# A change to a kernel

A Trainium2 kernel in raw Bass. Each change is traced through the code before it is run; then its result is given, and at the end why.

## The inputs

From the reference program:

~~~python
kernel_name = 'mk_perceiver_d1_seqx_r2_9a9e29'
~~~

The reference program's inputs, by name, type and shape:

~~~text
x: float32 [16, 64, 512]
ctx_1024: float32 [16, 1601, 512]
L0_xattn_Wq: float32 [512, 512]
L0_xattn_bq: float32 [512]
L0_xattn_Wk: float32 [512, 512]
L0_xattn_bk: float32 [512]
L0_xattn_Wv: float32 [512, 512]
L0_xattn_bv: float32 [512]
L0_attn_c_attn_w: float32 [1536, 512]
L0_attn_c_attn_b: float32 [1536]
L0_attn_q2l_w: float32 [32, 32]
L0_attn_q2l_b: float32 [32]
L0_attn_kv2l_w: float32 [32, 32]
L0_attn_kv2l_b: float32 [32]
L0_attn_l2o_w: float32 [32, 32]
L0_attn_l2o_b: float32 [32]
L0_attn_wqk_w: float32 [32, 32]
L0_attn_wqk_b: float32 [32]
L0_attn_cproj_w: float32 [512, 512]
L0_attn_cproj_b: float32 [512]
L0_ffn_W1: float32 [2048, 512]
L0_ffn_b1: float32 [2048]
L0_ffn_W2: float32 [512, 2048]
L0_ffn_b2: float32 [512]
~~~

## The kernel

This version passes the check below. Parts that the changes do not touch are left out, as marked.

~~~python
from collections import namedtuple
from contextlib import ExitStack
import numpy as np
from concourse import mybir
ALU = mybir.AluOpType
ACT = mybir.ActivationFunctionType
F32 = mybir.dt.float32
BF16 = mybir.dt.bfloat16
F8 = mybir.dt.float8e4
AX_X = mybir.AxisListType.X
P = 128
B, T, D = 16, 64, 512
S = 1601
PAIR = 2
NP = B // PAIR
KC = D // P
H, HD = 16, 32
GH = P // HD
F = 4 * D
FT = S // P
REM = S - FT * P
NT = FT + 1
GT = 2
NG = FT // GT + 1
LOADS = [(0, 4), (4, 8), (8, 12), (12, 13)]
SCALAR_GROUPS = (0, 2, 3, 4, 5, 6)
XSCALE = float(D) ** -0.5
ASCALE = float(HD) ** -0.5
EPS = 1e-5
QB = 127.0
ROUND = 12582912.0
NEG = -1e30
FfnBuffers = namedtuple("FfnBuffers", "hidden hq hq_t xq xq_t")
def group_tiles(g):
    return list(range(GT * g, min(GT * g + GT, NT)))
def group_cols(g):
    return GT * P if g < NG - 1 else REM
def rows_of(t):
    return P if t < FT else REM
def build(nc, x, ctx, xWq, xbq, xWk, xbk, xWv, xbv, caw, cab, q2lw, q2lb, kv2lw, kv2lb,
          l2ow, l2ob, wqkw, wqkb, cpw, cpb, W1, b1, W2, b2, ident_in, rope_in, mask_in, out):
# ... lines 42 to 45 left out
    with ExitStack() as stack:
        def sb(name, shape, dt=F32):
            return stack.enter_context(nc.sbuf_tensor(name, shape, dt))
        signals = {}
        def sem(name):
            if name not in signals:
                signals[name] = stack.enter_context(nc.semaphore(name))
            return signals[name]
        def nth(pair, per, k):
            return pair * per + (k + 1)
        ctx_nat = sb("ctx_nat", [P, PAIR, NT, D])
        ctx_t = sb("ctx_t", [P, PAIR * 2 * KC * GT * P])
# ... lines 58 to 81 left out
        blat_row = sb("blat_row", [P, 3 * D])
        bv_row = sb("bv_row", [P, D])
        bout_row = sb("bout_row", [P, D])
        b2_row = sb("b2_row", [P, D])
        kb_row = sb("kb_row", [P, D])
        mask = sb("mask", [P, T])
        ident = sb("ident", [P, P])
        ident_b = sb("ident_b", [P, P], BF16)
        rope = sb("rope", [P, 2, HD])
        small = sb("small", [P, 128])
        psum = stack.enter_context(nc.psum_tensor("psum", [P, 8, 512], F32))
        banks = [psum[:, n, :] for n in range(8)]
        tr_banks, s_banks, d_banks = banks[0:4], banks[4:6], banks[6:8]
        v_bank = tr_banks[3]
        def ctx_t_of(b, g):
            w = KC * GT * P
            at = (b * 2 + g % 2) * w
            return ctx_t[:, at:at + w].rearrange("p (k s) -> p k s", k=KC)
        p_t = ctx_t[:, 0:NT * P].rearrange("p (j q) -> p j q", j=NT)
        y_n = scores[:, 0:D]
        y_t = xn_t
        q_lat, k_lat, rope_tmp = arena_a[:, 0:D], arena_a[:, D:2 * D], arena_a[:, 2 * D:4 * D]
        att = arena_a[:, 0:H * T].rearrange("p (h k) -> p h k", h=H)
        att_two = arena_a[:, 0:H * T].rearrange("p (m k) -> p m k", k=2 * T)
        k_bd = arena_b[:, :].rearrange("p (c g k) -> p c g k", c=KC, g=GH)
        att_t = arena_b[:, 0:H // 2 * P].rearrange("p (m q) -> p m q", m=H // 2)
        q_rt = x1n_t
        def ffn_buffers(c):
            free = ctx_nat[:, :, :, :].rearrange("p b j d -> p (b j d)")
            first, second = (arena_a, arena_b) if c else (free[:, 0:F], free[:, F:2 * F])
            bf = second[:, 0:F].bitcast(BF16)
            return FfnBuffers(hidden=first[:, 0:F], hq=bf[:, 0:F], hq_t=bf[:, F:2 * F].rearrange("p (k q) -> p k q", q=P),
                              xq=bf[:, F:F + D], xq_t=bf[:, F + D:F + 2 * D].rearrange("p (k q) -> p k q", k=KC))
        ya_t = qf_t
        def flat_(t):
            return t[:, :, :].rearrange("p k n -> p (k n)")
        def col(n, w=1):
            return small[:, n:n + w]
        ln_cols = {1: 0, 2: 16, 3: 32}
        c_dot, m_grp, m_row, m_neg, e_bias, e_sum, e_rec = 48, 49, 56, 57, 58, 59, 60
        h_max, h_am, h_rec, h_rs, h_sc, x_am, x_rec, x_rs, x_sc = 61, 65, 66, 67, 68, 69, 70, 71, 72
        a_neg, a_sum = 73, 89
        q_bias, bqbk, half, wqkb_col, w1s, w2s = 105, 109, 110, 111, 112, 113
        t1, t1n, t2, t2n = 114, 115, 116, 117
        slots = [ctx_nat[:, :, :, :].rearrange("p b j d -> p (b j d)")[:, n * 2048:(n + 1) * 2048] for n in range(6)]
        slots += [ctx_t[:, n * 2048:(n + 1) * 2048] for n in range(2)]
        slots = [s.rearrange("p (k n) -> p k n", k=KC) for s in slots]
        bd_nat = arena_a[:, 0:4 * P].rearrange("p (m n) -> p m n", m=4)
        bd_t = arena_a[:, 4 * P:6 * P].rearrange("p (m n) -> p m n", m=2)
        bk_wide = arena_a[:, 6 * P:10 * P].rearrange("p (k n) -> p k n", k=KC)
        l2ob_wide = arena_a[:, 10 * P:11 * P]
        cab_wide = scores[:, 0:3 * KC * P].rearrange("p (k n) -> p k n", k=3 * KC)
        ones = x2n[:, P:2 * P]
        cols_in = x2n[:, 0:32]
        lat_rows = x2n[:, 32:96]
        cpb_row = y_out
        cp_t = arena_b[:, :].rearrange("p (k n) -> p k n", k=KC)
        abs_sum = x2n[:, 2 * P:2 * P + 16]
        abs_tot = x2n[:, 2 * P + 16:2 * P + 18]
        wsc = x2n[:, 2 * P + 18:2 * P + 22]
        abs_junk = x1n[:, :].bitcast(BF16)
        stages = [arena_a, arena_b]
        neg_part = [x2[:, :].bitcast(BF16), y_out[:, :].bitcast(BF16)]
        tern = [v_bd[:, 0, :, :, :].rearrange("p m e l -> p (m e l)").bitcast(BF16), flat_(qf_t).bitcast(BF16), flat_(x1n_t).bitcast(BF16), x1n[:, :].bitcast(BF16)]
        WQ, WK, WV, CP, CA = 0, 1, 2, 3, 4
        slot_of = [6, 7, 0, 3, 4, 2, 5] + [1, 6, 7, 1, 6, 7, 1, 6]
        blocks = [xWq, xWk, xWv, cpw] + [caw[r * D:(r + 1) * D, :] for r in range(3)]
        blocks += [W1[n * D:(n + 1) * D, :] for n in range(4)]
        blocks += [W2[:, n * D:(n + 1) * D] for n in range(4)]
        FFN0 = 7
        made = [("fold", m) for m in range(KC)] + [("kb", 0), ("cols", 0)]
        made += [("wv", k) for k in range(KC)] + [("cp", k) for k in range(KC)] + [("bd", 0)]
        made += [("lat", n) for n in range(3 * KC)] + [("blat", r) for r in range(3)]
        made += [("wout", c) for c in range(KC)] + [("bout", 0)]
        PIECES = 16
        def evac_engine(u):
            return {"bd": 0, "cols": 1, "kb": 0, "blat": 1, "bout": 1}.get(made[u][0], u % 2)
        def made_count(name, n):
            u = made.index((name, n))
            return sum(evac_engine(v) == evac_engine(u) for v in range(u + 1))
        pro_full = [sem("pro_full_act"), sem("pro_full_dve")]
        pro_free = [sem("pro_free_act"), sem("pro_free_dve")]
        totals = [sum(evac_engine(u) == e for u in range(len(made))) for e in (0, 1)]
        def wait_made(eng, name, n):
            u = made.index((name, n))
            eng.wait_ge(pro_free[evac_engine(u)], made_count(name, n))
        tail_uses = ["f_xqt"] + [f"f_h{n}" for n in range(4)] + ["a_xt", "f_hqt0", "f_hqt1", "f_o",
                     "a_q", "a_k", "a_qt", "a_kt", "a_qf"] + [f"a_s{n}" for n in range(2)] + [
                     f"a_pt{n}" for n in range(2)] + ["a_y", "a_o"]
        last_uses = ["a_xt", "a_q", "a_k", "f_xqt"] + [f"f_h{n}" for n in range(4)] + [
            "a_qt", "a_kt", "a_qf", "a_s0", "a_s1", "f_hqt0", "f_hqt1", "f_o", "a_pt0", "a_pt1", "a_y", "a_o"]
        def tail_bank(name):
            return d_banks[tail_uses.index(name) % 2]
        def flat(t):
            return t[:, :, :].rearrange("p k n -> p (k n)")
        def made_dst(kind, n):
            if kind == "fold":
                return wqk_fold[:, n, :]
            if kind == "kb":
                return kb_row[:, :]
            if kind == "wv":
                return wv_t[:, n, :]
            if kind == "cp":
                return cp_t[:, n, :]
            if kind == "lat":
                return wlat_t[:, n % KC, (n // KC) * D:(n // KC + 1) * D]
            if kind == "wout":
                return wout_t[:, n, :]
            raise AssertionError(kind)
        def tern_dst(n):
            blk, part = divmod(n, 2)
            if blk < 4:
                at = blk * D + part * D // 2
                return w1_t[:, :, at:at + D // 2]
            return w2_t[:, (blk - 4) * 4:(blk - 3) * 4, part * D // 2:(part + 1) * D // 2]
        def tern_bank(n):
            return d_banks[n % 2].bitcast(BF16).rearrange("p (m n) -> p m n", m=KC)
        def copy_group(eng, b, g):
            w = len(group_tiles(g))
            r = rows_of(group_tiles(g)[-1])
            at = psum[:, 2 * b:2 * b + w, :].rearrange("p t (k s) -> p k t s", k=KC)[:, :, :, 0:r]
            to = ctx_t_of(b, g)[:, :, :].rearrange("p k (t s) -> p k t s", s=P)[:, :, 0:w, 0:r]
            if w == 1:
                at, to = at[:, :, 0, :], to[:, :, 0, :]
            return eng.activation(to, at, ACT.Copy) if eng is nc.scalar else eng.tensor_copy(to, at)
        def copy_keys(eng, g):
            r = slice(g * HD, (g + 1) * HD)
            to, at = k_bd[r, :, g, :], tail_bank("a_kt")[r, :].rearrange("p (k q) -> p k q", k=KC)
            return eng.activation(to, at, ACT.Copy) if eng is nc.scalar else eng.tensor_copy(to, at)
        def copy_probs(eng, n):
            t0, t1_ = 4 * n, min(4 * n + 4, NT)
            r = rows_of(t1_ - 1)
            to = p_t[0:r, t0:t1_, :].rearrange("p j q -> p (j q)")
            at = tr_banks[n][0:r, 0:(t1_ - t0) * P]
            return eng.activation(to, at, ACT.Copy) if eng is nc.scalar else eng.tensor_copy(to, at)
        block = stack.enter_context(nc.Block())
        @block.sync
        def _(sp):
            def load_block(n):
                sp.dma_start(slots[slot_of[n]], blocks[n].rearrange("(k p) n -> p k n", p=P)).then_inc(sem(f"slot_in{slot_of[n]}"), 16)
            def load_ctx_of(i, q, b):
                t0, t1_ = LOADS[q]
                if q < len(LOADS) - 1:
                    sp.dma_start(ctx_nat[:, b, t0:t1_, :], ctx_full[i, b, :, t0:t1_, :]).then_inc(sem(f"ctx_in{q}"), 16)
                else:
                    sp.dma_start(ctx_nat[0:REM, b, t0, :], ctx_rest[i, b]).then_inc(sem(f"ctx_in{q}"), 16)
            def load_ctx(i, q):
                for b in range(PAIR):
                    load_ctx_of(i, q, b)
            for k in range(KC):
                for n in (WQ, WK):
                    sp.dma_start(slots[slot_of[n]][:, k, :], blocks[n][k * P:(k + 1) * P, :]).then_inc(sem(f"fold_in{k}"), 16)
            sp.dma_start(x_in[:, :], x_pairs[0]).then_inc(sem("x_in"), 16)
            for n in range(WV, FFN0 + 1):
                load_block(n)
            wait_made(sp, "fold", KC - 1)
            wait_made(sp, "kb", 0)
            load_block(FFN0 + 1)
            wait_made(sp, "cols", 0)
            load_block(FFN0 + 2)
            wait_made(sp, "wv", KC - 1)
            wait_made(sp, "wv", KC - 2)
            load_ctx_of(0, 0, 0)
            for n in range(3, 8):
                sp.wait_ge(sem("abs_sum"), 2 * (n - 2))
                load_block(FFN0 + n)
                if n == 4:
                    wait_made(sp, "lat", KC - 1)
                    wait_made(sp, "lat", KC - 2)
                    load_ctx_of(0, 0, 1)
            wait_made(sp, "lat", 3 * KC - 1)
            wait_made(sp, "lat", 3 * KC - 2)
            load_ctx_of(0, 1, 1)
            sp.wait_ge(sem("abs_sum"), 14)
            load_ctx_of(0, 1, 0)
            wait_made(sp, "bout", 0)
            wait_made(sp, "wout", KC - 1)
            wait_made(sp, "wout", KC - 2)
            sp.sem_inc(sem("stored"), 16)
            def load_x(i):
                sp.wait_ge(sem("c_xn"), i + 1)
                sp.wait_ge(sem("c_xb"), i + 1)
                sp.dma_start(x_in[:, :], x_pairs[i + 1]).then_inc(sem("x_in"), 16)
            for n in range(8):
                if n == 2:
                    load_ctx(0, 2)
                    load_ctx(0, 3)
                    load_x(0)
                if n >= 2:
                    sp.wait_ge(sem("tern_made"), 2 * (n - 1))
                sp.dma_start(stages[n % 2][:, :].rearrange("p (k n) -> p k n", k=KC),
                             blocks[FFN0 + n].rearrange("(k p) n -> p k n", p=P)).then_inc(sem(f"stage_in{n % 2}"), 16)
            def body(i, c, a, f):
                if c is True:
                    load_x(i)
                if f:
                    sp.wait_ge(sem("f_o_free"), i - 1)
                    sp.dma_start(out_pairs[i - 2], y_out[:, :]).then_inc(sem("stored"), 16)
                if c and c != "last":
                    for q in range(len(LOADS)):
                        sp.wait_ge(sem(f"c_pv{q}"), i + 1)
                        load_ctx(i + 1, q)
            body(0, "first", False, False)
            body(1, True, True, False)
            with sp.Fori(2, NP - 1) as i:
                body(i, True, True, True)
            body(NP - 1, "last", True, True)
            body(NP, False, True, True)
            body(NP + 1, False, False, True)
            sp.wait_ge(sem("stored"), 16 * (NP + 1))
        @block.gpsimd
        def _(pool):
            nc.gpsimd.memset(arena_a[:, 0:4 * P], 0.0).then_inc(sem("bd_zero"), 1)
            nc.gpsimd.memset(ones, 1.0).then_inc(sem("ones"), 1)
            nc.gpsimd.memset(col(half), -0.5).then_inc(sem("half"), 1)
            pool.wait_ge(sem("bd_zero"), 1)
            for m, w in enumerate((q2lw, kv2lw, wqkw, l2ow)):
                for g in range(GH):
                    pool.dma_start(bd_nat[g * HD:(g + 1) * HD, m, g * HD:(g + 1) * HD], w).then_inc(sem("bd_in"), 16)
            pool.wait_ge(sem("half"), 1)
            def rsqrt(n, value):
                pool.wait_ge(sem(f"ln{n}_var"), value)
                nc.gpsimd.tensor_tensor(col(ln_cols[n] + 9), col(ln_cols[n] + 8), col(half), ALU.pow).then_inc(sem(f"ln{n}_rstd"), 1)
            rsqrt(1, 1)
            def body(i, c, a, f):
                if a and not f and c:
                    pool.wait_ge(sem("tern_turned"), PIECES)
                    nc.gpsimd.memset(v_bd[:, :, :, :, :], 0.0).then_inc(sem("v_zero"), 1)
                if a and not c:
                    rsqrt(2, i)
                    pool.wait_ge(sem("a_y"), i - 1)
                    nc.gpsimd.memset(arena_b[:, :], 0.0).then_inc(sem("a_zero"), 1)
                    pool.wait_ge(sem("c_x1n"), i)
                    nc.gpsimd.tensor_tensor(x1[:, :], x1[:, :], bout_row[:, :], ALU.add).then_inc(sem("c_x1b"), 1)
                    rsqrt(3, i - 1)
                    pool.wait_ge(sem("a_x2n"), i - 1)
                    nc.gpsimd.tensor_tensor(x2[:, :], x2[:, :], b2_row[:, :], ALU.add).then_inc(sem("a_x2b"), 1)
                    return
                if f:
                    rsqrt(3, i - 1)
                if a:
                    rsqrt(2, i)
                if f:
                    pool.wait_ge(sem("a_x2n"), i - 1)
                    nc.gpsimd.tensor_tensor(x2[:, :], x2[:, :], b2_row[:, :], ALU.add).then_inc(sem("a_x2b"), 1)
                if a:
                    pool.wait_ge(sem("c_x1n"), i)
                    nc.gpsimd.tensor_tensor(x1[:, :], x1[:, :], bout_row[:, :], ALU.add).then_inc(sem("c_x1b"), 1)
                if c:
                    if c != "first":
                        pool.wait_ge(sem("c_x1"), i)
                    else:
                        pool.wait_ge(sem("rows_in"), 16 * 8)
                    pool.wait_ge(sem("c_xn"), i + 1)
                    nc.gpsimd.tensor_tensor(xb[:, :], x_in[:, :], bv_row[:, :], ALU.add).then_inc(sem("c_xb"), 1)
                    if c != "last":
                        rsqrt(1, i + 2)
                if a:
                    if f:
                        pool.wait_ge(sem("f_o"), i - 1)
                    else:
                        pool.wait_ge(sem("tern_made"), PIECES)
                    pool.sem_inc(sem("pool_passed"), 1)
                    nc.gpsimd.memset(arena_b[:, :], 0.0).then_inc(sem("a_zero"), 1)
            body(0, "first", False, False)
            body(1, True, True, False)
            with pool.Fori(2, NP - 1) as i:
# ... lines 349 to 353 left out
        def _(pe):
            def transposes(bank, src, width):
                for n in range(width // P):
                    mm = nc.tensor.transpose(bank[:, n * P:(n + 1) * P], src(n), ident[:, :])
                return mm
            def product(bank, lhs, rhs, k=KC):
                for n in range(k):
                    mm = nc.tensor.matmul(bank, lhs(n), rhs(n), start=(n == 0), stop=(n == k - 1))
                return mm
            def staged(n):
                return slots[slot_of[n]]
            def loaded(n):
                pe.wait_ge(sem(f"slot_in{slot_of[n]}"), 16)
            for u, (kind, n) in enumerate(made):
                bank = banks[u % 8]
# ... lines 369 to 390 left out
                elif kind in ("wv", "cp"):
                    if kind == "wv" and n == 0:
                        pe.wait_ge(sem("ident_in"), 16)
                        pe.wait_ge(sem("ident_b"), 1)
                    s = WV if kind == "wv" else CP
                    loaded(s)
                    mm = transposes(bank, lambda v: staged(s)[:, v, n * P:(n + 1) * P], D)
                elif kind == "lat":
                    r, m = divmod(n, KC)
                    loaded(CA + r)
# ... lines 401 to 404 left out
                elif kind == "blat":
                    pe.wait_ge(sem("wide"), 1)
                    for c in range(KC):
                        mm = nc.tensor.matmul(bank[:, c * P:(c + 1) * P], cab_wide[:, n * KC + c, :],
                                              bd_t[:, min(n, 1), :], start=True, stop=True)
                elif kind == "wout":
                    wait_made(pe, "cp", KC - 1)
                    wait_made(pe, "cp", KC - 2)
                    mm = nc.tensor.matmul(bank[:, :], bd_nat[:, 3, :], cp_t[:, n, :], start=True, stop=True)
                elif kind == "bout":
                    mm = product(bank[:, :], lambda k: l2ob_wide, lambda k: cp_t[:, k, :])
                mm.then_inc(pro_full[evac_engine(u)], 1)
            for e in (0, 1):
                pe.wait_ge(pro_free[e], totals[e])
            def body(i, c, a, f):
                def claim(name):
                    n = tail_uses.index(name)
                    order = last_uses if a and not c else tail_uses
                    before = [u for u in order[:order.index(name)]
                              if tail_uses.index(u) % 2 == n % 2 and (a if u[0] == "a" else f)]
                    if before:
                        last = before[-1]
# ... lines 427 to 431 left out
                        elif last[:3] == "a_s":
                            pe.wait_ge(sem("a_s_free"), nth(i - 1, 2, int(last[3])))
                        else:
                            pe.wait_ge(sem(last + "_free"), i - 1 if last[0] == "f" else i)
                    return tail_bank(name)
                def tern_turn(count=1):
                    for _ in range(count if c == "first" else 0):
                        n = next(pieces)
                        pe.wait_ge(sem("tern_made"), n + 1)
# ... lines 441 to 448 left out
                def ctx_transposes(g):
                    if not c:
                        return
                    for b in range(PAIR):
                        if g > 0:
                            pe.wait_ge(sem(f"c_ctxt_{b}"), nth(i, NG, g - 1))
                        for t in group_tiles(g):
                            if b == 0:
                                for q, (t0, _) in enumerate(LOADS):
                                    if t == t0:
                                        pe.wait_ge(sem(f"ctx_in{q}"), (i + 1) * 32)
                            r = rows_of(t)
                            bank = tr_banks[2 * b + t % GT]
                            for k in range(KC):
                                mm = nc.tensor.transpose(bank[:, k * P:k * P + r], ctx_nat[0:r, b, t, k * P:(k + 1) * P],
                                                         ident[0:r, 0:r])
                        mm.then_inc(sem(f"c_tr_{b}"), 1)
# ... lines 466 to 480 left out
                def c_xnt():
                    pe.wait_ge(sem("c_xn"), i + 1)
                    if c != "first":
                        pe.wait_ge(sem("c_x1"), i)
                    transposes(s_banks[1], lambda k: xn[:, k * P:(k + 1) * P], D).then_inc(sem("c_xt"), 1)
                def c_query():
                    pe.wait_ge(sem("c_xt_free"), i + 1)
                    for m in range(KC):
                        mm = product(s_banks[0][:, m * P:(m + 1) * P], lambda k: wqk_fold[:, k, m * P:(m + 1) * P],
                                     lambda k: xn_t[:, k, :])
                    mm.then_inc(sem("c_q"), 1)
# ... lines 492 to 512 left out
                def c_yt():
                    pe.wait_ge(sem("c_yn"), i + 1)
                    transposes(tr_banks[0], lambda k: y_n[:, k * P:(k + 1) * P], D).then_inc(sem("c_yt"), 1)
                def c_wv():
                    pe.wait_ge(sem("c_yt_free"), i + 1)
                    product(s_banks[1][:, :], lambda k: y_t[:, k, :], lambda k: wv_t[:, k, :]).then_inc(sem("c_o"), 1)
                def f_xqt():
                    bank = claim("f_xqt")[:, :].bitcast(BF16)
                    pe.wait_ge(sem("a_xq"), i - 1)
                    for k in range(KC):
                        mm = nc.tensor.transpose(bank[:, k * P:(k + 1) * P], buf.xq[:, k * P:(k + 1) * P], ident_b[:, :])
                    mm.then_inc(sem("f_xqt"), 1)
                def f_hidden():
                    pe.wait_ge(sem("f_xqt_free"), i - 1)
                    for n in range(4):
                        bank = claim(f"f_h{n}")
                        pe.sem_inc(sem("pe_passed"), 1)
                        product(bank[:, :], lambda k: buf.xq_t[:, k, :],
                                lambda k: w1_t[:, k, n * D:(n + 1) * D]).then_inc(sem("f_h"), 1)
                def f_hqt():
                    pe.wait_ge(sem("f_hq"), i - 1)
                    for n in range(2):
                        bank = claim(f"f_hqt{n}")[:, :].bitcast(BF16)
                        for k in range(8):
                            at = (8 * n + k) * P
                            mm = nc.tensor.transpose(bank[:, k * P:(k + 1) * P], buf.hq[:, at:at + P], ident_b[:, :])
                        mm.then_inc(sem(f"f_hqt{n}"), 1)
                def f_o():
                    bank = claim("f_o")
                    for n in range(2):
                        pe.wait_ge(sem(f"f_hqt{n}_free"), i - 1)
                    pe.sem_inc(sem("pe_passed"), 1)
                    product(bank[:, :], lambda k: buf.hq_t[:, k, :], lambda k: w2_t[:, k, :], F // P).then_inc(sem("f_o"), 1)
                def a_xt():
                    bank = claim("a_xt")
                    pe.wait_ge(sem("c_x1n"), i)
                    transposes(bank, lambda k: x1n[:, k * P:(k + 1) * P], D).then_inc(sem("a_xt"), 1)
                def a_lat(name, r):
                    bank = claim(name)
                    pe.wait_ge(sem("a_xt_free"), i)
                    product(bank[:, :], lambda k: x1n_t[:, k, :],
                            lambda k: wlat_t[:, k, r * D:(r + 1) * D]).then_inc(sem(name), 1)
# ... lines 555 to 565 left out
                def a_turn(name, src):
                    bank = claim(name)
                    pe.wait_ge(sem("a_rope"), i)
                    transposes(bank, lambda k: src[:, k * P:(k + 1) * P], D).then_inc(sem(name), 1)
                def a_qf():
                    bank = claim("a_qf")
                    pe.wait_ge(sem("a_qt_free"), i)
                    for k in range(KC):
                        mm = nc.tensor.matmul(bank[:, k * P:(k + 1) * P], wqk_bd[:, :], q_rt[:, k, :], start=True, stop=True)
                    mm.then_inc(sem("a_qf"), 1)
                def a_scores():
                    pe.wait_ge(sem("a_qf_free"), i)
                    for n in range(2):
                        pe.wait_ge(sem(f"a_kt{n}_free"), i)
                    w = GH * T
                    for n in range(KC):
                        if n % 2 == 0:
                            bank = claim(f"a_s{n // 2}")
                        for b in range(PAIR):
                            at = bank[b * T:(b + 1) * T, n % 2 * w:(n % 2 + 1) * w].rearrange("p (g k) -> p g k", g=GH)
                            mm = nc.tensor.matmul(at, qf_t[:, n, b * T:(b + 1) * T], k_bd[:, n, :, b * T:(b + 1) * T],
                                                  start=True, stop=True)
                        if n % 2:
                            mm.then_inc(sem("a_s"), 1)
                def a_probs():
                    pe.wait_ge(sem("a_norm"), i)
                    for n in range(2):
                        bank = claim(f"a_pt{n}")
                        transposes(bank, lambda k: att_two[:, 4 * n + k, :], D).then_inc(sem(f"a_pt{n}"), 1)
                def a_y():
                    bank = claim("a_y")
                    for n in range(2):
                        pe.wait_ge(sem(f"a_pt{n}_free"), i)
                    for k in range(KC):
                        for b in range(PAIR):
                            for e in range(2):
                                two = 2 * k + e
                                at = k * P + b * T
                                mm = nc.tensor.matmul(bank[e * T:(e + 1) * T, at:at + T],
                                                      v_bd[:, b, two, :, :].rearrange("p e l -> p (e l)"),
                                                      att_t[:, two, b * T:(b + 1) * T], start=True, stop=True)
                    mm.then_inc(sem("a_y"), 1)
                def a_o():
                    bank = claim("a_o")
                    pe.wait_ge(sem("a_y_free"), i)
                    product(bank[:, :], lambda k: ya_t[:, k, :], lambda k: wout_t[:, k, :]).then_inc(sem("a_o"), 1)
                pieces = iter(range(PIECES))
                buf = ffn_buffers(c)
                if not c and a:
                    a_xt()
                    a_lat("a_q", 0)
                    a_lat("a_k", 1)
                    f_xqt()
                    a_values()
                    f_hidden()
                    a_turn("a_qt", q_lat)
                    a_turn("a_kt", k_lat)
                    a_qf()
                    a_scores()
                    f_hqt()
                    f_o()
                    a_probs()
                    a_y()
                    a_o()
                    return
                ctx_transposes(0)
                if c:
                    c_xnt()
                ctx_transposes(1)
                if c == "first":
                    pe.wait_ge(sem("abs_sum"), PIECES)
                    pe.wait_ge(sem("ones"), 1)
                    nc.tensor.matmul(d_banks[0][:, 0:PIECES], ones, abs_sum, start=True, stop=True).then_inc(sem("w_sum"), 1)
                if c:
                    c_query()
                ctx_transposes(2)
                if f:
                    f_xqt()
                ctx_scores(0)
                tern_turn()
                if f:
                    f_hidden()
                ctx_scores(1)
                tern_turn()
                ctx_transposes(3)
                ctx_scores(2)
                tern_turn(2)
                ctx_transposes(4)
                if a:
                    a_xt()
                ctx_scores(3)
                tern_turn(2)
                if f:
                    f_hqt()
                ctx_transposes(5)
                tern_turn(2)
                if f:
                    f_o()
                if a:
                    a_lat("a_q", 0)
                    a_lat("a_k", 1)
                ctx_scores(4)
                tern_turn()
                ctx_transposes(6)
                ctx_scores(5)
                tern_turn()
                ctx_scores(6)
                tern_turn(2)
                if a:
                    a_values()
                    a_turn("a_qt", q_lat)
                    a_turn("a_kt", k_lat)
                if c:
                    c_probs()
                if a:
                    a_qf()
                    a_scores()
                if c:
                    c_values()
                tern_turn(2)
                if a:
                    a_probs()
                if c:
                    c_yt()
                tern_turn(2)
                if a:
                    a_y()
                if c:
                    c_wv()
                if a:
                    a_o()
            body(0, "first", False, False)
            pe.wait_ge(sem("tern_out"), PIECES)
            body(1, True, True, False)
            with pe.Fori(2, NP - 1) as i:
                body(i, True, True, True)
            body(NP - 1, "last", True, True)
            body(NP, False, True, True)
            body(NP + 1, False, False, True)
        @block.scalar
        def _(act):
            def load(dst, src, signal):
                act.dma_start(dst, src).then_inc(sem(signal), 16)
            def row(src, parts=P):
                return src.rearrange("(a n) -> a n", a=1).to_broadcast([parts, src.shape[0]])
            with nc.allow_non_contiguous_dma(reason="bias vectors as columns"):
                load(cols_in[:, 0:4], xbq.rearrange("(k p) -> p k", p=P), "bqk_in")
                load(cols_in[:, 4:8], xbk.rearrange("(k p) -> p k", p=P), "bqk_in")
                load(ident[:, :], ident_in, "ident_in")
                load(rope[:, :, :], rope_in, "consts_in")
                load(mask[:, :], mask_in, "consts_in")
                load(cols_in[:, 8:20], cab.rearrange("(k p) -> p k", p=P), "cols_in")
                for g in range(GH):
                    load(cols_in[g * HD:(g + 1) * HD, 20:21], l2ob.rearrange("(p a) -> p a", a=1), "cols_in")
                    load(small[g * HD:(g + 1) * HD, wqkb_col:wqkb_col + 1], wqkb.rearrange("(p a) -> p a", a=1), "cols_in")
            load(lat_rows[:, 0:HD], row(q2lb), "rows_in")
            load(lat_rows[:, HD:2 * HD], row(kv2lb), "rows_in")
            load(bv_row[:, :], row(xbv), "rows_in")
            load(cpb_row[:, :], row(cpb), "rows_in")
            load(b2_row[:, :], row(b2), "rows_in")
            for n in range(3):
                load(b1_row[:, n * 768:min(F, (n + 1) * 768)], row(b1[n * 768:min(F, (n + 1) * 768)]), "rows_in")
            def abs_block(n):
                slot = slot_of[FFN0 + n]
                act.wait_ge(sem(f"slot_in{slot}"), 16 * slot_of[WV:FFN0 + n + 1].count(slot))
                for m in (2 * n, 2 * n + 1):
                    if m:
                        act.wait_ge(sem("abs_sum"), m)
                    at = slots[slot][:, :, :].rearrange("p k n -> p (k n)")[:, m % 2 * 1024:(m % 2 + 1) * 1024]
                    nc.scalar.activation(abs_junk, at, ACT.Abs, accum_out=abs_sum[:, m:m + 1]).then_inc(sem("abs_sum"), 1)
            abs_at = {("lat", 0): 0, ("lat", 3): 1, ("lat", 6): 2, ("lat", 9): 3, ("wout", 0): 4, ("wout", 1): 5,
                      ("wout", 2): 6, ("bout", 0): 7}
            for u, (kind, n) in enumerate(made):
                if (kind, n) in abs_at:
                    abs_block(abs_at[kind, n])
                if evac_engine(u):
                    continue
                bank = banks[u % 8]
                act.wait_ge(pro_full[0], made_count(kind, n))
                if kind == "bd":
                    nc.scalar.activation(bd_t[:, :, :].rearrange("p m n -> p (m n)"), bank[:, 0:2 * P], ACT.Copy)
                    done = nc.scalar.activation(wqk_bd[:, :], bank[:, 2 * P:3 * P], ACT.Copy)
                else:
                    done = nc.scalar.activation(made_dst(kind, n), bank[:, :], ACT.Copy)
                done.then_inc(pro_free[0], 1)
            def body(i, c, a, f):
                def ctx_out(g):
                    if not c:
                        return
                    if g >= 2:
                        act.wait_ge(sem("c_s"), nth(i, NG, g - 2))
                    for b in range(PAIR):
                        if b == 0 or g in SCALAR_GROUPS:
                            act.wait_ge(sem(f"c_tr_{b}"), nth(i, NG, g))
                            copy_group(nc.scalar, b, g).then_inc(sem(f"c_ctxt_{b}"), 1)
                def tern_out(count):
                    for _ in range(count if c == "first" else 0):
                        n = next(pieces)
                        act.wait_ge(sem("tern_turned"), n + 1)
                        nc.scalar.activation(tern_dst(n), tern_bank(n), ACT.Copy, saturate=False).then_inc(sem("tern_out"), 1)
                def hidden_gelu():
                    for n in range(4):
                        act.wait_ge(sem("f_h_free"), nth(i - 2, 4, n))
                        part = buf.hidden[:, n * D:(n + 1) * D]
                        nc.scalar.activation(part, part, ACT.Gelu).then_inc(sem("f_gelu"), 1)
                def hq_out():
                    act.wait_ge(sem("f_hqt0"), i - 1)
                    nc.scalar.activation(buf.hq_t[:, 0:8, :].rearrange("p k q -> p (k q)"), tail_bank("f_hqt0")[:, :].bitcast(BF16),
                                         ACT.Copy).then_inc(sem("f_hqt0_free"), 1)
                def xt_out():
                    act.wait_ge(sem("a_xt"), i)
                    nc.scalar.activation(flat(x1n_t), tail_bank("a_xt")[:, :], ACT.Copy).then_inc(sem("a_xt_free"), 1)
                def query_key_out():
                    act.wait_ge(sem("a_qt"), i)
                    nc.scalar.activation(flat(q_rt), tail_bank("a_qt")[:, :], ACT.Copy).then_inc(sem("a_qt_free"), 1)
                    act.wait_ge(sem("a_kt"), i)
                    act.wait_ge(sem("a_zero"), i)
                    for g in range(2):
                        done = copy_keys(nc.scalar, g)
                    done.then_inc(sem("a_kt0_free"), 1)
                def qf_out():
                    act.wait_ge(sem("a_qf"), i)
                    nc.scalar.activation(flat(qf_t), tail_bank("a_qf")[:, :], ACT.Identity,
                                         bias=col(wqkb_col)).then_inc(sem("a_qf_free"), 1)
                def att_exp():
                    act.wait_ge(sem("a_max"), i)
                    for h in range(H):
                        done = nc.scalar.activation(att[:, h, :], att[:, h, :], ACT.Exp, bias=col(a_neg + h),
                                                    accum_out=col(a_sum + h))
                    done.then_inc(sem("a_exp"), 1)
                def att_out():
                    act.wait_ge(sem("a_pt0"), i)
                    nc.scalar.activation(att_t[:, 0:4, :].rearrange("p m q -> p (m q)"), tail_bank("a_pt0")[:, :],
                                         ACT.Copy).then_inc(sem("a_pt0_free"), 1)
                def y_out_of_psum():
                    act.wait_ge(sem("a_y"), i)
                    nc.scalar.activation(flat(ya_t), tail_bank("a_y")[:, :], ACT.Copy).then_inc(sem("a_y_free"), 1)
                pieces = iter(range(PIECES))
                buf = ffn_buffers(c)
                if not c and a:
                    xt_out()
                    query_key_out()
                    qf_out()
                    hidden_gelu()
                    att_exp()
                    hq_out()
                    att_out()
                    y_out_of_psum()
                    return
                ctx_out(0)
                if c:
                    act.wait_ge(sem("c_xt"), i + 1)
                    nc.scalar.activation(flat(xn_t), s_banks[1][:, :], ACT.Copy).then_inc(sem("c_xt_free"), 1)
                ctx_out(1)
                ctx_out(2)
                tern_out(2)
                if f:
                    hidden_gelu()
                ctx_out(3)
                tern_out(2)
                ctx_out(4)
                tern_out(2)
                if a:
                    xt_out()
                if f:
                    hq_out()
                ctx_out(5)
                tern_out(3)
                ctx_out(6)
                tern_out(1)
                if c:
                    act.wait_ge(sem("c_bias"), i + 1)
                    nc.scalar.activation(scores[:, :], scores[:, :], ACT.Exp, bias=col(e_bias), scale=XSCALE,
                                         accum_out=col(e_sum)).then_inc(sem("c_exp"), 1)
                tern_out(2)
                if a:
                    query_key_out()
                if c:
                    act.wait_ge(sem("c_pt0"), i + 1)
                    copy_probs(nc.scalar, 0).then_inc(sem("c_pt0_free"), 1)
                if a:
                    qf_out()
                if c:
                    act.wait_ge(sem("c_pt2"), i + 1)
                    copy_probs(nc.scalar, 2).then_inc(sem("c_pt2_free"), 1)
                tern_out(2)
                if a:
                    att_exp()
                    att_out()
                if c:
                    act.wait_ge(sem("c_yt"), i + 1)
                    nc.scalar.activation(flat(y_t), tr_banks[0][:, :], ACT.Copy).then_inc(sem("c_yt_free"), 1)
                tern_out(2)
                if a:
                    y_out_of_psum()
            body(0, "first", False, False)
            body(1, True, True, False)
            with act.Fori(2, NP - 1) as i:
                body(i, True, True, True)
            body(NP - 1, "last", True, True)
            body(NP, False, True, True)
            body(NP + 1, False, False, True)
        @block.vector
        def _(dve):
            vec = nc.vector
            def over_rows(ap, n):
                return ap.unsqueeze(2).to_broadcast([P, ap.shape[1], n])
            def per_head(ap, m):
                return ap.unsqueeze(1).to_broadcast([P, m, ap.shape[1]])
            def step(done, name, pair, per, k):
                done.then_inc(sem(name), 1)
                dve.wait_ge(sem(name), nth(pair, per, k))
            def moments(n, src, value):
                at = ln_cols[n]
                step(vec.bn_stats(col(at, 6), src), f"ln{n}_step", value - 1, 2, 0)
                dve.sem_inc(sem("dve_passed"), 1)
                step(vec.bn_aggr(col(at + 6, 2), col(at, 6)), f"ln{n}_step", value - 1, 2, 1)
                vec.tensor_scalar(col(at + 8), col(at + 7), EPS, None, ALU.add).then_inc(sem(f"ln{n}_var"), 1)
            def normalise(n, src, dst, value, done):
                at = ln_cols[n]
                dve.wait_ge(sem(f"ln{n}_rstd"), value)
                vec.tensor_scalar(dst, src, col(at + 6), col(at + 9), ALU.subtract, ALU.mult).then_inc(sem(done), 1)
            def layer_norm(n, src, dst, value, done):
                moments(n, src, value)
                normalise(n, src, dst, value, done)
            def quantize(name, per, k, src, dst, am, rec, rs, sc, wcol, pair, done):
                step(vec.tensor_scalar(col(am), col(am), EPS, None, ALU.max), name, pair, per, k)
                vec.tensor_scalar(col(sc), col(am), col(wcol), None, ALU.mult)
                step(vec.reciprocal(col(rec), col(am)), name, pair, per, k + 1)
                step(vec.tensor_scalar(col(rs), col(rec), QB, None, ALU.mult), name, pair, per, k + 2)
                step(vec.tensor_scalar(src, src, col(rs), ROUND, ALU.mult, ALU.add), name, pair, per, k + 3)
                vec.tensor_scalar(dst, src, ROUND, QB, ALU.subtract, ALU.min).then_inc(sem(done), 1)
# ... lines 898 to 918 left out
            for u, (kind, n) in enumerate(made):
# ... lines 920 to 922 left out
                dve.wait_ge(pro_full[1], made_count(kind, n))
                if kind in ("blat", "bout"):
                    dve.wait_ge(sem("rows_in"), 16 * 8)
                if kind == "blat":
                    at = min(n, 1) * HD
                    done = vec.tensor_tensor(blat_row[:, n * D:(n + 1) * D].rearrange("p (h l) -> p h l", l=HD),
                                             bank.rearrange("p (h l) -> p h l", l=HD),
                                             per_head(lat_rows[:, at:at + HD], H), ALU.add)
                elif kind == "bout":
                    done = vec.tensor_tensor(bout_row[:, :], bank, cpb_row[:, :], ALU.add)
                elif kind == "cols":
                    vec.tensor_copy(col(q_bias, KC), bank[:, 0:KC])
                    done = vec.tensor_copy(col(bqbk), bank[:, KC:KC + 1])
                else:
                    done = vec.tensor_copy(made_dst(kind, n), bank)
                done.then_inc(pro_free[1], 1)
            def weight_scales():
                dve.wait_ge(sem("w_sum"), 1)
                vec.tensor_reduce(abs_tot, d_banks[0][:, 0:PIECES].rearrange("p (w m) -> p w m", w=2), AX_X,
                                  ALU.add).then_inc(sem("w_scale"), 1)
                dve.wait_ge(sem("w_scale"), 1)
# ... lines 944 to 951 left out
            def body(i, c, a, f):
                def ctx_out(g):
                    if c and g not in SCALAR_GROUPS:
                        dve.wait_ge(sem("c_tr_1"), nth(i, NG, g))
                        copy_group(vec, 1, g).then_inc(sem("c_ctxt_1"), 1)
                def scores_out(g):
                    if c:
                        at = GT * P * g
                        w = group_cols(g)
                        dve.wait_ge(sem("c_s"), nth(i, NG, g))
                        vec.tensor_scalar(scores[:, at:at + w], s_banks[g % 2][:, 0:w], 1.0, None, ALU.mult, ALU.max,
                                          accum_out=col(m_grp + g)).then_inc(sem("c_s_free"), 1)
                def x_quant():
                    dve.wait_ge(sem("a_x2n"), i - 1)
                    step(vec.tensor_reduce(col(x_am), x2n[:, :], AX_X, ALU.max, apply_absolute_value=True),
                         "f_step", i - 2, 11, 0)
                    quantize("f_step", 11, 1, x2n[:, :], buf.xq, x_am, x_rec, x_rs, x_sc, w1s, i - 2, "a_xq")
                def xq_out():
                    dve.wait_ge(sem("f_xqt"), i - 1)
                    vec.tensor_copy(flat(buf.xq_t), tail_bank("f_xqt").bitcast(BF16)[:, 0:D]).then_inc(sem("f_xqt_free"), 1)
                def hidden_out(n):
                    if f:
                        dve.wait_ge(sem("f_h"), nth(i - 2, 4, n))
                        vec.scalar_tensor_tensor(buf.hidden[:, n * D:(n + 1) * D], tail_bank(f"f_h{n}"), col(x_sc),
                                                 b1_row[:, n * D:(n + 1) * D], ALU.mult, ALU.add).then_inc(sem("f_h_free"), 1)
                def hidden_max():
                    for n in range(4):
                        dve.wait_ge(sem("f_gelu"), nth(i - 2, 4, n))
                        last = vec.tensor_reduce(col(h_max + n), buf.hidden[:, n * D:(n + 1) * D], AX_X, ALU.max,
                                                 apply_absolute_value=True)
                    step(last, "f_step", i - 2, 11, 5)
                def hidden_quant():
                    step(vec.tensor_reduce(col(h_am), col(h_max, 4), AX_X, ALU.max), "f_step", i - 2, 11, 6)
                    quantize("f_step", 11, 7, buf.hidden, buf.hq, h_am, h_rec, h_rs, h_sc, w2s, i - 2, "f_hq")
                def hq_out():
                    dve.wait_ge(sem("f_hqt1"), i - 1)
                    vec.tensor_copy(buf.hq_t[:, 8:16, :].rearrange("p k q -> p (k q)"),
                                    tail_bank("f_hqt1").bitcast(BF16)).then_inc(sem("f_hqt1_free"), 1)
                def result():
                    dve.wait_ge(sem("f_o"), i - 1)
                    dve.wait_ge(sem("a_x2b"), i - 1)
                    dve.wait_ge(sem("stored"), i * 16 - 16)
                    vec.scalar_tensor_tensor(y_out[:, :], tail_bank("f_o"), col(h_sc), x2[:, :], ALU.mult,
                                             ALU.add).then_inc(sem("f_o_free"), 1)
                def query_key_out():
                    for n, name in enumerate(("a_q", "a_k")):
                        dve.wait_ge(sem(name), i)
                        vec.tensor_tensor(arena_a[:, n * D:(n + 1) * D], tail_bank(name), blat_row[:, n * D:(n + 1) * D],
                                          ALU.add).then_inc(sem(name + "_free"), 1)
# ... lines 1001 to 1024 left out
                def keys_out():
                    dve.wait_ge(sem("a_kt"), i)
                    dve.wait_ge(sem("a_zero"), i)
                    for g in range(2, GH):
                        done = copy_keys(vec, g)
                    done.then_inc(sem("a_kt1_free"), 1)
                def att_max():
                    for n in range(2):
                        dve.wait_ge(sem("a_s"), nth(i - 1, 2, n))
                        vec.scalar_tensor_tensor(att[:, 8 * n:8 * n + 8, :], tail_bank(f"a_s{n}").rearrange("p (h k) -> p h k", h=8),
                                                 ASCALE, per_head(mask[:, :], 8), ALU.mult, ALU.add).then_inc(sem("a_s_free"), 1)
                    dve.wait_ge(sem("a_s_free"), nth(i - 1, 2, 1))
                    vec.tensor_reduce(col(a_neg, H), att, AX_X, ALU.max, negate=True).then_inc(sem("a_max"), 1)
                def att_norm():
                    dve.wait_ge(sem("a_exp"), i)
                    step(vec.reciprocal(col(a_sum, H), col(a_sum, H)), "a_step", i - 1, 2, 1)
                    vec.tensor_tensor(att, att, over_rows(col(a_sum, H), T), ALU.mult).then_inc(sem("a_norm"), 1)
                def att_out():
                    dve.wait_ge(sem("a_pt1"), i)
                    vec.tensor_copy(att_t[:, 4:8, :].rearrange("p m q -> p (m q)"),
                                    tail_bank("a_pt1")).then_inc(sem("a_pt1_free"), 1)
                def add_x2():
                    dve.wait_ge(sem("a_o"), i)
                    dve.wait_ge(sem("c_x1b"), i)
                    step(vec.tensor_tensor(x2[:, :], tail_bank("a_o"), x1[:, :], ALU.add), "a_o_free", i - 1, 1, 0)
                def ternary(count):
                    for _ in range(count if c == "first" else 0):
                        make_tern(next(pieces))
                pieces = iter(range(PIECES))
                buf = ffn_buffers(c)
                if not c and a:
# ... lines 1056 to 1083 left out
                ctx_out(1)
                if c == "first":
                    weight_scales()
                if f:
# ... lines 1088 to 1129 left out
                if a:
                    rotate()
                else:
                    scores_out(4)
                scores_out(5)
# ... lines 1135 to 1162 left out
                if c:
                    dve.wait_ge(sem("c_o"), i + 1)
                    dve.wait_ge(sem("c_xb"), i + 1)
                    step(vec.tensor_tensor(x1[:, :], s_banks[1], xb[:, :], ALU.add), "c_x1", i, 1, 0)
            body(0, "first", False, False)
            body(1, True, True, False)
            with dve.Fori(2, NP - 1) as i:
# ... lines 1170 to 1173 left out
NAMES = ["x", "ctx_1024", "L0_xattn_Wq", "L0_xattn_bq", "L0_xattn_Wk", "L0_xattn_bk", "L0_xattn_Wv", "L0_xattn_bv",
# ... lines 1175 to 1177 left out
def shape_constants():
    inv_freq = 1.0 / 10000.0 ** (np.arange(0, HD, 2, dtype=np.float32) / np.float32(HD))
    freqs = np.outer(np.arange(T, dtype=np.float32), inv_freq.astype(np.float32))
    cos = np.repeat(np.cos(freqs), 2, axis=1)
    sin = np.repeat(np.sin(freqs), 2, axis=1) * np.tile([-1.0, 1.0], HD // 2)
    rope = np.tile(np.stack([cos, sin], axis=1), (PAIR, 1, 1)).astype(np.float32)
    seen = np.arange(T)[None, :] <= np.arange(P)[:, None] % T
    return {"ident": np.eye(P, dtype=np.float32), "rope": rope, "mask": np.where(seen, 0.0, NEG).astype(np.float32)}
def kernel(**inputs):
    import concourse.bacc as bacc
    from concourse.bass_utils import run_bass_kernel_spmd
    nc = bacc.Bacc("TRN2", target_bir_lowering=False, num_devices=1)
    given = {n: np.ascontiguousarray(inputs[n]) for n in NAMES}
    given.update(shape_constants())
    args = [nc.dram_tensor("in_" + n, a.shape, F32, kind="ExternalInput").ap() for n, a in given.items()]
    out = nc.dram_tensor("out", (B, T, D), F32, kind="ExternalOutput").ap()
    build(nc, *args, out)
    r = run_bass_kernel_spmd(nc, [{"in_" + n: a for n, a in given.items()}], core_ids=[0])
    return r.results[0]["out"]
~~~

## The check

Each version is built for the chip and then run in the instruction-level simulator with its race detector on. The run must end, and the outputs must be finite and agree with the reference within bounds. A version can fail by a data race, a semaphore race, a deadlock, NaN or inf, wrong values, a read of memory that it has not written, or a refusal by the build. The simulator fills memory that was never written with NaN and refuses most reads of bytes that still belong to an earlier tile.

## Change 1, to the kernel above

~~~diff
--- before.py
+++ after.py
@@ -632,12 +632,12 @@
                 if c:
                     c_xnt()
                 ctx_transposes(1)
+                if c:
+                    c_query()
                 if c == "first":
                     pe.wait_ge(sem("abs_sum"), PIECES)
                     pe.wait_ge(sem("ones"), 1)
                     nc.tensor.matmul(d_banks[0][:, 0:PIECES], ones, abs_sum, start=True, stop=True).then_inc(sem("w_sum"), 1)
-                if c:
-                    c_query()
                 ctx_transposes(2)
                 if f:
                     f_xqt()
@@ -733,8 +733,7 @@
                         act.wait_ge(sem("abs_sum"), m)
                     at = slots[slot][:, :, :].rearrange("p k n -> p (k n)")[:, m % 2 * 1024:(m % 2 + 1) * 1024]
                     nc.scalar.activation(abs_junk, at, ACT.Abs, accum_out=abs_sum[:, m:m + 1]).then_inc(sem("abs_sum"), 1)
-            abs_at = {("lat", 0): 0, ("lat", 3): 1, ("lat", 6): 2, ("lat", 9): 3, ("wout", 0): 4, ("wout", 1): 5,
-                      ("wout", 2): 6, ("bout", 0): 7}
+            abs_at = {("lat", 0): 0, ("lat", 3): 1, ("lat", 6): 2, ("lat", 9): 3, ("wout", 0): 4}
             for u, (kind, n) in enumerate(made):
                 if (kind, n) in abs_at:
                     abs_block(abs_at[kind, n])
@@ -748,6 +747,7 @@
                 else:
                     done = nc.scalar.activation(made_dst(kind, n), bank[:, :], ACT.Copy)
                 done.then_inc(pro_free[0], 1)
+            abs_block(5)
             def body(i, c, a, f):
                 def ctx_out(g):
                     if not c:
@@ -816,7 +816,11 @@
                 if c:
                     act.wait_ge(sem("c_xt"), i + 1)
                     nc.scalar.activation(flat(xn_t), s_banks[1][:, :], ACT.Copy).then_inc(sem("c_xt_free"), 1)
+                if c == "first":
+                    abs_block(6)
                 ctx_out(1)
+                if c == "first":
+                    abs_block(7)
                 ctx_out(2)
                 tern_out(2)
                 if f:
~~~

### Trace

1. Hunks in order.
 - PE body: `c_query()` moves ahead of the `abs_sum` wait and the `w_sum` matmul. It touches `s_banks[0]` (bank 4), `wqk_fold`, `xn_t`, and `c_q`; the matmul uses bank 6.
 - Scalar prologue: `abs_at` keeps blocks 0 to 4.
 - Scalar, after the `made` loop: `abs_block(5)`.
 - Scalar body, first trip: `abs_block(6)` goes between the `xn_t` copy and `ctx_out(1)`, and `abs_block(7)` between `ctx_out(1)` and `ctx_out(2)`. These touch `slots`, `abs_junk`, `abs_sum` and, by position, `ctx_t`.

2. The `c_query` move. It waits on `c_xt_free` at 1, which scalar increments after `ctx_out(0)` and the `xn_t` copy, both ahead of `abs_block(6)`. Bank 4's prologue evacuations, and the `wqk_fold` writes, are covered by `pe.wait_ge(pro_free[e], totals[e])`. The `w_sum` matmul writes bank 6, so the two do not share a bank. This hunk closes.

3. Could the new order deadlock?
 - Block 4 raises `abs_sum` to 10 and block 5 to 12, both before the body.
 - PE's `ctx_transposes(0)` and `(1)` read tiles 0 to 3 and need `ctx_in0` at 32. Its two loads follow the `wv` waits and the `n == 4` turn (`abs_sum` 4), so neither needs blocks 6 or 7.
 - Block 6 raises `abs_sum` to 14 and releases `load_ctx_of(0, 1, 0)`, which tiles 4 and 5 need in `ctx_transposes(2)`.
 - Block 7 raises it to 16 after `ctx_out(1)`, whose transposes PE issues before its wait for 16.
 The scalar queue reaches both blocks without needing their own result, so these printed waits form no cycle.

4. Which slots do blocks 5, 6 and 7 read? `slot_of[7:15]` is 1, 6, 7, 1, 6, 7, 1, 6. Block 5 is index 12, slot 7; block 6 is index 13, slot 1; block 7 is index 14, slot 6. Slot 1 is `ctx_nat` columns 2048 to 4095, which is pair 0, tiles 4 to 7. Its overwrite, `load_ctx_of(0, 1, 0)`, still follows `sp.wait_ge(sem("abs_sum"), 14)`. Block 6 closes.

5. Slots 6 and 7 are `ctx_t[:, n * 2048:(n + 1) * 2048]`, the two halves of the 4096-column `ctx_t`. `ctx_t_of(b, g)` has w = 4·2·128 = 1024 and `at = (b * 2 + g % 2) * w`. So b = 0, g = 0 occupies 0 to 1023 and b = 0, g = 1 occupies 1024 to 2047, both in slot 6. For b = 1 the range is 2048 to 4095, slot 7.

6. Slot 7: block 5 precedes `ctx_out(0)` on the scalar queue, and scalar's own wait for `abs_sum` at 11 ahead of its second half covers the first half's read of columns 2048 to 3071, the ones that the b = 1, g = 0 copy overwrites. Its load is waited at `slot_in7`. The vector copy for b = 1, g = 1 follows `c_tr_1`, and that transpose follows a `c_ctxt_1` increment made after block 5. This closes.

7. Slot 6: is the load of index 14 finished before `ctx_out(0)` writes columns 0 to 1023? Sync issues it after `sp.wait_ge(sem("abs_sum"), 10)` at n = 7. Its completion raises `slot_in6`; the count over indices 8, 11 and 14 is 3, so 48. Among printed lines only `abs_block(7)` waits for 48. Before `ctx_out(0)`, scalar has waited for `slot_in7`, its `pro_full` counts and `c_tr_0` at 1. `c_tr_0` rests on `ctx_in0`, whose loads sync issued before this one. The Trainium skill's DMA page gives ordering through the completion semaphore, and the completions of loads issued before this one prove nothing about it. The activation into `ctx_t[:, 0:1024]` and the DMA into the same bytes are therefore unordered.

8. Consequence if the DMA happens to land early: `ctx_out(0)` and `ctx_out(1)` replace all 2048 columns of slot 6 with context, except that neither waits for block 7. `abs_block(7)` then sums context magnitudes in place of the last W2 block, giving a wrong W2 scale. If it lands late, it overwrites transposed context that the score products read. Either order damages finite data.

9. Remaining places. `abs_junk` is `x1n`; its ternary use lies in left-out lines of `make_tern`, while PE still gates `w_sum` on `PIECES` = 16. The bodies of `weight_scales` and `ctx_scores` are partly left out and are not needed for step 7.

10. Forecast: the unordered writes by DMA and scalar engine to `ctx_t[:, 0:2048]` are met first and should be reported as a data race. Wrong values from the spoiled W2 sum rank behind it, as they show only at the final comparison.

Verdict before the run: it fails with a data race (chance of passing: 3 in 100).

### Result

The version failed with a data race.

~~~text
RaceCondition: Single-core race (core 0)
WRITE(ctx_t) without proper synchronization with prior op WRITE(ctx_t) that updates slot_in6 to 48, but this WRITE only waited on slot_in6 >= 32. The prior op is SDMA packets on HWDGE queue of SP (qSPDynamicHW) engines 0,1,2,3,4,5,6,7,8,9,10,11,12,13,14,15 (#23 on engine 0).
Prior Instruction I-87 :  SP DMACopy wait:S[abs_sum]>=10 out=[dt.float32@ctx_t_set:[[4096, 128], [512, 4], [1, 512]]] in=[dt.float32@in_L0_ffn_W2_set+1536:[[2048, 128], [262144, 4], [1, 512]]] queue=qSPDynamicHW mode=Copy oob_is_err=True cce_op=AluOpType.bypass single_packet=False ant_dge_precooked=True  update:S[slot_in6]+=16
Current Instruction I-2620 : ACT Activation wait:S[c_tr_0]>=1 out=[dt.float32@ctx_t_set:[[4096, 128], [1, 1024]]] in=[dt.float32@psum_set:[[4096, 128], [128, 4], [512, 2], [1, 128]], 0, 1, 0] func=ActivationFunctionType.Copy  update:S[c_ctxt_0]++1
~~~

## Trying a fix

Step 7 found this fault. I-87 is the block 7 load raising `slot_in6` to 48; I-2620 is `ctx_out(0)` for b = 0, covered only by block 4's wait for 32. `abs_block(7)` must precede it, and block 6 with it, because block 7 waits for `abs_sum` at 14.

~~~diff
--- before.py
+++ after.py
@@ -813,13 +813,12 @@
                     y_out_of_psum()
                     return
+                if c == "first":
+                    abs_block(6)
+                    abs_block(7)
                 ctx_out(0)
                 if c:
                     act.wait_ge(sem("c_xt"), i + 1)
                     nc.scalar.activation(flat(xn_t), s_banks[1][:, :], ACT.Copy).then_inc(sem("c_xt_free"), 1)
-                if c == "first":
-                    abs_block(6)
                 ctx_out(1)
-                if c == "first":
-                    abs_block(7)
                 ctx_out(2)
                 tern_out(2)
~~~

Block 7 now waits for `slot_in6` at 48 and reads slot 6 before any context copy writes it, which also preserves the W2 sum. Its load needs only `abs_sum` at 10, so no wait depends on `ctx_out(0)`. Blocks 5 to 7 still follow all scalar evacuations, and `c_query()` stays early. The remaining risk is a left-out line that relied on blocks 5 or 6 preceding the last `pro_free` counts. Chance of passing: 92 in 100.

The patched version passed the check.

The patch cures the fault: block 7 waits for its load and sums slot 6 before `ctx_out(0)` writes there, and no race is left in the simulator, though the patched version was not run on a chip. It gives up part of the change: blocks 6 and 7 no longer run behind the first copies, and block 7 is back where the scalar queue had it. The `c_query()` move stays, but was not tested alone. The load of block 7 needs more than `abs_sum` at 10: sync issues it behind its earlier waits for `pro_free` counts as well. Those counts come from the prologue, so none of them needs `ctx_out(0)`.

## Why change 1 failed

The deciding rule comes from the Trainium skill's DMA page: a DMA's data has landed for certain only once its full semaphore count has been waited for. Before the change, `abs_block(7)` stood in the prologue, so the scalar queue held that wait ahead of every context copy.

A chip could be harmed too, as nothing orders the two writes: a late DMA overwrites transposed context, an early one leaves context to be summed as weights. Chip behaviour is not run.

The trace in hindsight. Step 7 decided it: it counted 48 for index 14, found that only `abs_block(7)` waits for it, and named the same DMA and activation as the message. Steps 4 to 6 also hold: `slot_of` gives block 6 slot 1, and block 5 reads slot 7 ahead of the body. Step 9 left `make_tern` and `weight_scales` open as left-out lines; the verdict did not rest on them. It calls the body of `ctx_scores` partly left out, but none of that body is printed. The wrong W2 sum of step 8 would come from block 7 standing behind the context copies, if the DMA landed early; it was not observed, since the race was reported first.

To carry over. When a consumer that waits for a DMA's semaphore is moved later in a queue, list every instruction, on this queue or another, that its wait no longer precedes. Check whether any of them reads or writes the DMA's destination, under its own name or through an aliased buffer, without another wait that covers that DMA.
